# A change to a kernel

A Trainium2 kernel in raw Bass. Each change is traced through the code before it is run; then its result is given, and at the end why.

## The inputs

From the reference program:

~~~python
kernel_name = 'mk_early_fusion_embed_d1_tok_img512_r4_fb93b4'
~~~

The reference program's inputs, by name, type and shape:

~~~text
x: float32 [16, 1, 128, 128]
x_txt: int32 [16, 77]
mask_BS_f1_0: float32 [16, 77]
L0_tok_W1_w: float32 [128, 256]
L0_tok_W1_b: float32 [128]
L0_tok_W1_sw: float32 [128, 256]
L0_tok_W1_sb: float32 [128]
L0_tok_W2_w: float32 [128, 256]
L0_tok_W2_b: float32 [128]
L0_tok_W2_sw: float32 [128, 256]
L0_tok_W2_sb: float32 [128]
L0_tok_W3_w: float32 [128, 128]
L0_tok_W3_b: float32 [128]
L0_tok_eps_in1: float32 [256]
L0_tok_eps_out1: float32 [128]
L0_tok_eps_in2: float32 [256]
L0_tok_eps_out2: float32 [128]
L0_txt_item_emb: float32 [100001, 128]
L0_txt_pos_emb: float32 [200, 128]
L0_txt_Wq: float32 [4, 128, 128]
L0_txt_bq: float32 [4, 128]
L0_txt_Wk: float32 [4, 128, 128]
L0_txt_bk: float32 [4, 128]
L0_txt_Wv: float32 [4, 128, 128]
L0_txt_bv: float32 [4, 128]
L0_txt_Wo: float32 [4, 128, 128]
L0_txt_bo: float32 [4, 128]
L0_txt_ln1_g: float32 [4, 128]
L0_txt_ln1_b: float32 [4, 128]
L0_txt_ln2_g: float32 [4, 128]
L0_txt_ln2_b: float32 [4, 128]
L0_txt_W1: float32 [4, 128, 512]
L0_txt_b1: float32 [4, 512]
L0_txt_W2: float32 [4, 512, 128]
L0_txt_b2: float32 [4, 128]
L0_txt_lnf_g: float32 [128]
L0_txt_lnf_b: float32 [128]
L0_attn_w_qkv: float32 [384, 128]
L0_attn_b_qkv: float32 [384]
L0_attn_w_u: float32 [128, 128]
L0_attn_b_u: float32 [128]
L0_attn_w_out: float32 [128, 128]
L0_attn_b_out: float32 [128]
L0_ffn_gate_w: float32 [16, 128]
L0_ffn_expert_bias: float32 [16]
L0_ffn_shared_gate_up: float32 [256, 128]
L0_ffn_shared_down: float32 [128, 128]
L0_ffn_expert_gate_up: float32 [16, 256, 128]
L0_ffn_expert_down: float32 [16, 128, 128]
~~~

## The kernel

This version passes the check below. Parts that the changes do not touch are left out, as marked.

~~~python
from contextlib import ExitStack
import numpy as np
import concourse.bass as bass
from concourse import mybir
F32 = mybir.dt.float32
F32R = mybir.dt.float32r
BF16 = mybir.dt.bfloat16
I32 = mybir.dt.int32
U32 = mybir.dt.uint32
ALU = mybir.AluOpType
ACT = mybir.ActivationFunctionType
AX = mybir.AxisListType
P = 128
D = 128
B = 16
NH, HD = 8, 16
VW = HD + 1
LAYERS = 4
S_IMG, S_TXT = 64, 77
S_ALL = S_IMG + S_TXT
K_JOINT = S_ALL // 2 + 1
IMG_TILES = B * S_IMG // P
TXT_TOKENS = B * S_TXT
TXT_TILES = -(-TXT_TOKENS // P)
TILES = IMG_TILES + TXT_TILES
LAST_ROWS = TXT_TOKENS - (TXT_TILES - 1) * P
COLS = TILES * P
T0 = IMG_TILES * P
FF = 4
E = 16
CHUNK_TILES = 3
CHUNK = CHUNK_TILES * P
CHUNKS = TILES // CHUNK_TILES
EW = 3 * D
STAGE = 4
EPS = 1e-5
FAR = -1e30
Q_SCALE = 1.0 / np.sqrt(HD)
EXP_CAP = 30.0
IMG_GROUPS = [(0, 4), (4, 4)]
TXT_GROUPS = [(8, 4), (12, 3), (15, 3)]
ALL_GROUPS = IMG_GROUPS + TXT_GROUPS
NG = len(TXT_GROUPS)
NI = len(IMG_GROUPS)
NA = len(ALL_GROUPS)
OUT_GROUPS = [(0, 4), (8, 4), (4, 2), (12, 3), (6, 2), (15, 3)]
NO = len(OUT_GROUPS)
OUT_EARLY = 4
ROUTE_TILES = [t for t0, nt in OUT_GROUPS for t in range(t0, t0 + nt)]
ROUTE_PARTS = [(0, sum(nt for _, nt in OUT_GROUPS[:OUT_EARLY])), (sum(nt for _, nt in OUT_GROUPS[:OUT_EARLY]), TILES)]
LOGIT_BANKS, GATE_BANKS = (6, 4), (4, 5, 6, 7, 4, 5)
TXT_SPARE = {11: (8, 2, 2), 12: (10, 2, 2)}
ALL_SPARE = {22: (0, 2, 1), 23: (2, 2, 1), 24: (8, 2, 2), 25: (10, 2, 2), 30: (4, 2, 3), 31: (12, 2, 4), 32: (14, 1, 4)}
TOK_STEPS = {3: 0, 4: 1}
TOK_TILES = IMG_TILES // LAYERS
TXT_ADDS = len(TXT_SPARE) + 2
ADDS = TXT_ADDS + NG
SPARE_COL = NH * VW
QK_ORDER = [("T", 0), ("QK", 0), ("T", 1), ("V", 0), ("QK", 1), ("T", 2), ("V", 1), ("QK", 2), ("V", 2)]
FFN_ORDER = ([(0, 0), (0, 1), ("O", 2), ("T", 1), (0, 2), (0, 3), (1, 0), (1, 1), ("T", 2), (1, 2), (1, 3), ("W", 0),
              ("I", 0)]
             + [(2, f) for f in range(FF)] + [("W", 1), ("W", 2)])
JOINT_ORDER = [("T", 0), ("T", 1), ("QKU", 0), ("QKU", 1), ("T", 2), ("T", 3), ("QKU", 2), ("V", 0), ("T", 4), ("V", 1),
               ("QKU", 3), ("V", 2), ("QKU", 4), ("V", 3)]
Q_BANKS, K_BANKS, V_BANKS = (6, 4, 1), (7, 0, 2), (5, 4, 6, 7)
T1_BANKS, T2_BANKS = (2, 3, 2), (1, 0, 1)
OUT_BANKS = (0, 1, 2, 3, 5, 7)
HIDDEN_BANKS, W2_BANKS = (2, 3, 5, 6, 7), (4, 0, 1)
TOK_BANK = 5
C_ID, C_CAUSAL, C_JOINT, C_MASKL, C_HEAD, C_POS = 0, 128, 205, 276, 353, 361
C_IOTA = 489
C_ALL = 505
PAD_ROW = 96
V_G1, V_B1, V_BQ, V_BK, V_G2, V_B2, V_BF = 0, 1, 2, 3, 4, 5, 6
V_ALL = 10
R_BV, R_BO, R_B2 = 0, 128, 256
JV_BQ, JV_BK, JV_BU = 0, 1, 2
JR_BV, JR_BO, JR_W3B, JR_FG, JR_FB, JR_EB = 0, 128, 256, 384, 512, 640
JR_ALL = 656
class Unit:
    def __init__(self, nq, nk, qcol, kslot, vals, mask_l, mask_r, c_off, kexp_no):
        self.nq, self.nk, self.qcol, self.kslot, self.vals = nq, nk, qcol, kslot, vals
        self.mask_l, self.mask_r, self.c_off, self.kexp_no = mask_l, mask_r, c_off, kexp_no
ROUND = 2 * (E + 1)
ROUNDS = CHUNKS // 2
LAG = 4
def expert_steps(engine, step):
    for r in range(LAG):
        step(0, r)
    with engine.Fori(0, ROUNDS - 1) as c:
        for r in range(LAG, ROUND + LAG):
            step(c, r)
    for r in range(LAG, ROUND + LAG):
        step(ROUNDS - 1, r)
def taken(c, r):
    return r < ROUND or not isinstance(c, int)
def norm_no(l, k):
    return l * (2 * NG + 1) + k
class Passed:
    def __init__(self, l):
        self.l = l
    def __call__(self, k):
        return self.l * B + k
    def group(self, g):
        return self.l * (B // 4) + g
    def values(self):
        return self.l * 4 + 4
def build(nc, a, out):
    ctx = ExitStack()
    with ctx:
        def sb(name, shape, dt=F32):
            return ctx.enter_context(nc.sbuf_tensor(name, shape, dt))
        def sem(name):
            return ctx.enter_context(nc.semaphore(name))
        const = sb("const", [P, C_ALL])
        ident = const[:, C_ID:C_ID + P]
# ... lines 117 to 148 left out
        jrow = sb("jrow", [P, JR_ALL])
# ... lines 150 to 152 left out
        gateT = sb("gateT", [P, COLS], F32R)
        top8 = sb("top8", [P, TILES, 8])
        place = sb("place", [P, TILES, 8], U32)
        gsum = sb("gsum", [P, TILES])
# ... lines 157 to 159 left out
        def after_keys(k):
            n = TILES * E
            return kT[:, k * n:(k + 1) * n].rearrange("p (t e) -> p t e", t=TILES)
        aff, route, route2, route3 = (after_keys(k) for k in range(4))
        with ExitStack() as early:
            def sbe(name, shape, dt=F32):
                return early.enter_context(nc.sbuf_tensor(name, shape, dt))
# ... lines 167 to 203 left out
        gates = sb("gates", [P, TILES, 2 * E], F32R)
        ps = ctx.enter_context(nc.psum_tensor("ps", [P, 8, 512], F32))
# ... lines 206 to 218 left out
        hlo_sb = sem("hlo_sb")
# ... lines 220 to 272 left out
        lg_psum = sem("lg_psum")
        aff_sb = sem("aff_sb")
        gates_sb = sem("gates_sb")
        gT_psum = sem("gT_psum")
        gT_sb = sem("gT_sb")
# ... lines 278 to 286 left out
        def kview(slot, nk):
            return k_exp[:, slot, 0:NH * nk].rearrange("p (h k) -> p h k", h=NH)
        def text_units():
            return [Unit(S_TXT, S_TXT, T0 + b * S_TXT, kview(b % 2, S_TXT), v_txt[:, b],
                         mask_l_bf[0:PAD_ROW + 1, :], txt_mask[0:PAD_ROW + 1, b, :],
                         (b % 4) * S_TXT, b) for b in range(B)]
        def joint_units():
            units = []
            for b in range(B):
                keys = kview(b % 2, K_JOINT)
                units.append(Unit(S_IMG, S_IMG, b * S_IMG, keys, v_joint[:, b], ident_bf[0:S_IMG, :],
                                  txt_mask[0:S_IMG, 0, 0:S_IMG], (b % 2) * S_IMG, b))
                units.append(Unit(S_TXT, K_JOINT, T0 + b * S_TXT, keys, v_joint[:, b], ident_bf[0:S_TXT, :],
                                  joint_mask[0:S_TXT, :], 2 * S_IMG + (b % 2) * S_TXT, b))
            return units
        def scores_at(i, u):
            s = 2 * (i % 2)
            return ps[0:u.nq, s:s + 2, 0:4 * u.nk]
        def attend_pe(pe, units, at, kexp_at, spare, project, added, before=lambda i: None,
                      after=lambda i: None):
            n = len(units)
# ... lines 308 to 412 left out
        def spread_keys(slot, nk, parts):
            at, dst = 0, kview(slot, nk)
            for col, n in parts:
                last = nc.gpsimd.tensor_tensor(
                    dst[:, :, at:at + n], kT[:, col:col + n].unsqueeze(1).broadcast_to([P, NH, n]),
                    head_mask.unsqueeze(2).broadcast_to([P, NH, n]), ALU.mult)
                at += n
            last.then_inc(kexp_sb, 1)
        def tile_stats(t0, nt):
            for t in range(t0, t0 + nt):
                last = nc.vector.bn_stats(stats[:, t, :], x_tok[:, t, :])
            return last
        def norm_moments(dve, group, n):
            t0, nt = group
            dve.wait_ge(ln_stats, n)
            nc.vector.memset(wait_carrier[:], 0.0)
            for t in range(t0, t0 + nt):
                last = nc.vector.bn_aggr(mv[:, t, :], stats[:, t, :])
            last.then_inc(ln_mv, 1)
        def norm_apply(dve, group, n):
            t0, nt = group
            dve.wait_ge(ln_rstd, n)
            for t in range(t0, t0 + nt):
                last = nc.vector.tensor_scalar(x_norm[:, t, :], x_tok[:, t, :], mv[:, t, 0:1],
                                               rstd[:, t:t + 1], ALU.subtract, ALU.mult)
            last.then_inc(xn_ready, 1)
        def norm_root(pool, group, n):
            s = slice(group[0], group[0] + group[1])
            pool.wait_ge(ln_mv, n)
            nc.gpsimd.tensor_tensor(veps[:, s], mv[:, s, 1], eps_t[:, s], ALU.add).then_inc(ln_eps, 1)
            pool.wait_ge(ln_eps, n)
            nc.gpsimd.tensor_tensor(rstd[:, s], veps[:, s], half_t[:, s], ALU.pow).then_inc(ln_rstd, 1)
        def norm_transpose(pe, group, n, bank):
            t0, nt = group
            pe.wait_ge(xn_ready, n)
            for t in range(t0, t0 + nt):
                last = nc.tensor.transpose(ps[:, bank, (t - t0) * P:(t - t0 + 1) * P], x_norm[:, t, :], ident)
            last.then_inc(xT_psum, 1)
        def group_cols(group):
            return slice(group[0] * P, (group[0] + group[1]) * P)
        def bank_cols(bank, group, col=0):
            return ps[:, bank, col:col + group[1] * P].rearrange("p (t d) -> p t d", t=group[1])
        def project_tokens(weights, src, t0, nt, b, col=0):
            for t in range(t0, t0 + nt):
                last = nc.tensor.matmul(ps[:, b, col + (t - t0) * P:col + (t - t0 + 1) * P], src[:, t * P:(t + 1) * P],
                                        weights, start=True, stop=True)
            return last
        def row_of(r, n, rows=P):
            return r[0:rows].unsqueeze(1).broadcast_to([rows, n, r.shape[1]])
# ... lines 462 to 511 left out
        def _(pool):
# ... lines 513 to 515 left out
            for t in range(TXT_TILES):
                rows = P if t < TXT_TILES - 1 else LAST_ROWS
                pool.indirect_dma_start(
                    out=x_tok[0:rows, IMG_TILES + t, :], out_offset=None, in_=a["item_emb"],
                    in_offset=bass.IndirectOffsetOnAxis(ap=idx[0:rows, t:t + 1], axis=0)
                ).then_inc(s_gather[0 if t < 4 else 1 if t < 7 else 2], 16)
            nc.gpsimd.memset(eps_t[:], EPS).then_inc(s_zero, 1)
            nc.gpsimd.memset(half_t[:], -0.5).then_inc(s_zero, 1)
# ... lines 524 to 527 left out
            nc.gpsimd.memset(v_joint[:], 1.0).then_inc(s_zero, 1)
            nc.gpsimd.memset(gateT[:].bitcast(F32), 0.0).then_inc(s_zero, 1)
            pool.wait_ge(s_zero, 6)
            pool.wait_ge(s_const, 16)
            with pool.Fori(0, LAYERS) as l:
# ... lines 533 to 549 left out
                pool.wait_ge(tok_den, l + 1)
                nc.gpsimd.tensor_tensor(ratio_t[:], ratio_t[:], gate_t[:], ALU.mult).then_inc(tok_part, 1)
                pool.wait_ge(tok_part, l * 2 + 1)
                nc.gpsimd.tensor_tensor(ratio_t[:], ratio_t[:], inner_t[:], ALU.mult).then_inc(tok_part, 1)
                for g, (t0, nt) in enumerate(TXT_GROUPS):
                    pool.wait_ge(xn_ready, norm_no(l, NG + g + 1))
                    nc.gpsimd.tensor_tensor(x_tok[:, t0:t0 + nt, :], x_tok[:, t0:t0 + nt, :],
                                            row_of(row[:, R_B2:R_B2 + D], nt), ALU.add).then_inc(bias_added, 1)
                n = norm_no(l, 2 * NG + 1)
                pool.wait_ge(ln_mv, n)
# ... lines 560 to 565 left out
            for g, (t0, nt) in enumerate(TXT_GROUPS):
# ... lines 567 to 569 left out
                nc.gpsimd.tensor_tensor(x_norm[:, t0:t0 + nt, :], x_norm[:, t0:t0 + nt, :],
                                        row_of(jrow[:, JR_FG:JR_FG + D], nt), ALU.mult).then_inc(gained, 1)
                pool.wait_ge(gained, g)
                nc.gpsimd.tensor_tensor(x_tok[:, t0:t0 + nt, :], x_norm[:, t0:t0 + nt, :],
                                        row_of(jrow[:, JR_FB:JR_FB + D], nt), ALU.add).then_inc(txt_done, 1)
            for g, group in enumerate(TXT_GROUPS):
                norm_root(pool, group, base + g + 1)
            for b in range(B):
# ... lines 578 to 587 left out
                if b in (10, 11, 14, 15):
                    g = (10, 11, 14, 15).index(b)
                    s = group_cols(OUT_GROUPS[g])
                    pool.wait_ge(ctxT_sb, LAYERS * 4 + (4 if g < 2 else 6))
                    nc.gpsimd.tensor_tensor(uT[:, s], uT[:, s], ctxT[:, s], ALU.mult).then_inc(ctx_u, 1)
                if b in (14, 15):
                    norm_root(pool, OUT_GROUPS[b - 14], base + NG + b - 13)
                for e in range(max(b - 2, 0), b - 1 if b < B - 1 else E + 1):
                    if e in (15, 16):
                        norm_root(pool, OUT_GROUPS[e - 13], base + NG + e - 12)
                    if e == E:
                        pool.wait_ge(ctxT_sb, LAYERS * 4 + 8)
                        for g in (4, 5):
                            s = group_cols(OUT_GROUPS[g])
                            nc.gpsimd.tensor_tensor(uT[:, s], uT[:, s], ctxT[:, s], ALU.mult).then_inc(ctx_u, 1)
                    pool.wait_ge(whi_sb, e + 1)
                    nc.gpsimd.tensor_tensor(w_lo[:, e, :], w_stage[:, e % STAGE, :], w_hi[:, e, :].bitcast(F32),
                                            ALU.subtract).then_inc(wlo_sb, 1)
            for g, group in enumerate(OUT_GROUPS):
                if g < 2:
# ... lines 608 to 610 left out
                nc.gpsimd.tensor_tensor(h_lo[:, s], hT[:, s], h_hi[:, s].bitcast(F32),
                                        ALU.subtract).then_inc(hlo_sb, 1)
            def low_part(c, r):
                if taken(c, r):
                    pool.wait_ge(hghi_sb, c * ROUND + (r + 1))
                    if r >= 2:
                        pool.wait_ge(d_psum, c * ROUND + (r - 1))
                    nc.gpsimd.tensor_tensor(hg_lo[:, r % 2, :], hg_t[:, r % 2, :], hg_hi[:, r % 2, :].bitcast(F32),
                                            ALU.subtract).then_inc(hglo_sb, 1)
            expert_steps(pool, low_part)
        @block.scalar
        def _(act):
            act.dma_start(noise[:, 0:6], a["noise_cols"]).then_inc(s_noise, 16)
            act.dma_start(noise[:, 6:6 + 2 * D], a["noise_rows"].broadcast_to([P, 2 * D])).then_inc(s_noise, 16)
            act.dma_start(tok_w[:].rearrange("p m c o -> p (m c o)"), a["tok_w"]).then_inc(s_tokin, 16)
            act.dma_start(tok_sw[:].rearrange("p m c o -> p (m c o)"), a["tok_sw"]).then_inc(s_tokin, 16)
            act.dma_start(tok_w3[:], a["tok_w3"]).then_inc(s_tokin, 16)
            act.dma_start(tok_b[:], a["tok_b"]).then_inc(s_tokin, 16)
            act.dma_start(jrow[:], a["jrow"].broadcast_to([P, JR_ALL])).then_inc(s_joint, 16)
            act.dma_start(jw[:], a["jw"]).then_inc(s_joint, 16)
            act.dma_start(jvec[:], a["jvec"]).then_inc(s_joint, 16)
# ... lines 632 to 637 left out
            def text_ctx(g):
                w = 4 * S_TXT
                nc.scalar.activation(ctxT[:, T0 + g * w:T0 + (g + 1) * w], ps[:, 7, 0:w],
                                     ACT.Copy).then_inc(ctxT_sb, 1)
            def joint_ctx(g):
                wi, wt = 2 * S_IMG, 2 * S_TXT
                nc.scalar.activation(ctxT[:, g * wi:(g + 1) * wi], ps[:, 7, 0:wi], ACT.Copy)
                nc.scalar.activation(ctxT[:, T0 + g * wt:T0 + (g + 1) * wt], ps[:, 7, wi:wi + wt],
                                     ACT.Copy).then_inc(ctxT_sb, 1)
            def norm_out(group, n, bank, gain=None, shift=None):
                act.wait_ge(xT_psum, n)
                dst, src = hT[:, group_cols(group)], ps[:, bank, 0:group[1] * P]
                if gain is None:
                    ins = nc.scalar.activation(dst, src, ACT.Copy)
                else:
                    ins = nc.scalar.activation(dst, src, ACT.Identity, bias=shift, scale=gain)
                ins.then_inc(hT_sb, 1)
# ... lines 655 to 665 left out
                def text_beside(i):
                    if i == 16:
                        norm_out(TXT_GROUPS[0], l * (2 * NG) + (NG + 1), T2_BANKS[0],
                                 vec[:, V_G2:V_G2 + 1], vec[:, V_B2:V_B2 + 1])
                    if i == 5:
                        act.wait_ge(tok_cap, l + 1)
                        nc.scalar.activation(exp_t[:], cap_t[:], ACT.Exp).then_inc(tok_exp, 1)
# ... lines 673 to 701 left out
            def tanh_context(groups):
                for group in groups:
                    s = group_cols(group)
                    nc.scalar.activation(hT[:, s], ctxT[:, s], ACT.Tanh, scale=0.5).then_inc(tanh_ctx, 1)
            def joint_beside(i):
                if i in (19, 27):
                    act.wait_ge(ctxT_sb, LAYERS * 4 + (4 if i == 19 else 6))
                if i in (19, 20, 27, 28):
                    g = (19, 20, 27, 28).index(i)
# ... lines 711 to 716 left out
                if i >= 2 and i % 2 == 0:
                    e = i // 2 - 1
                    act.wait_ge(s_expert[e % STAGE], 16 * (e // STAGE + 1))
                    nc.scalar.activation(w_hi[:, e, :], w_stage[:, e % STAGE, :], ACT.Copy).then_inc(whi_sb, 1)
            attend_act(act, joint_units(), lambda k: LAYERS * B + k, joint_ctx, joint_beside)
            act.wait_ge(s_zero, 6)
            nc.scalar.activation(table_carrier[:], eps_t[0:1, 0:1], ACT.Sigmoid)
            def affinities(part):
                r0, r1 = ROUTE_PARTS[part]
                act.wait_ge(lg_psum, part + 1)
                nc.scalar.activation(kT[:, r0 * E:r1 * E], ps[:, LOGIT_BANKS[part], r0 * E:r1 * E],
                                     ACT.Sigmoid).then_inc(aff_sb, 1)
            def high_part(g):
                s = group_cols(OUT_GROUPS[g])
                act.wait_ge(hT_sb, base + NA + g + 1)
                nc.scalar.activation(h_hi[:, s], hT[:, s], ACT.Copy).then_inc(hhi_sb, 1)
            for g in range(2, OUT_EARLY):
                norm_out(OUT_GROUPS[g], base + NA + g + 1, OUT_BANKS[g])
# ... lines 735 to 737 left out
            for g in range(OUT_EARLY, NO):
                norm_out(OUT_GROUPS[g], base + NA + g + 1, OUT_BANKS[g])
            affinities(1)
            for g in range(OUT_EARLY, NO):
                high_part(g)
            nc.scalar.activation(table_carrier[:], eps_t[0:1, 0:1], ACT.Silu)
            def take_gates():
                for g, group in enumerate(OUT_GROUPS):
                    act.wait_ge(gT_psum, g + 1)
                    nc.scalar.activation(gateT[0:2 * E, group_cols(group)], ps[0:2 * E, GATE_BANKS[g], 0:group[1] * P],
                                         ACT.Copy).then_inc(gT_sb, 1)
            def expert_act(c, r):
                if taken(c, r):
                    act.wait_ge(g_psum, c * ROUND + (r + 1))
                    if r >= 2:
                        act.wait_ge(su_sb, c * ROUND + (r - 1))
                    nc.scalar.activation(silu_t[:, r % 2, :], ps[:, r % 2, 0:CHUNK], ACT.Silu).then_inc(silu_sb, 1)
                    if r == 0:
                        take_gates()
                if r >= 1 and taken(c, r - 1):
                    j = r - 1
                    act.wait_ge(hg_sb, c * ROUND + (j + 1))
                    if j >= 2:
                        act.wait_ge(d_psum, c * ROUND + (j - 1))
                    nc.scalar.activation(hg_hi[:, j % 2, :], hg_t[:, j % 2, :], ACT.Copy).then_inc(hghi_sb, 1)
                if r >= 3 and (r - 3) % (E + 1) == E:
                    k = (r - 3) // (E + 1)
                    act.wait_ge(d_psum, c * ROUND + (k + 1) * (E + 1))
                    nc.scalar.activation(oT_t[:], ps[:, 6 + k % 2, 0:CHUNK], ACT.Copy).then_inc(oT_sb, 1)
            expert_steps(act, expert_act)
        @block.tensor
        def _(pe):
            pe.wait_ge(s_const, 16)
            pe.wait_ge(s_masks, 1)
            with pe.Fori(0, LAYERS) as l:
                pe.wait_ge(s_wqkv, l * 16 + 16)
                def values(j):
                    if j == 1:
                        pe.wait_ge(q_sb, l * NG + 2)
                        pe.wait_ge(hT_sb, l * (2 * NG) + 2)
                    for b in range(4 * j, 4 * j + 4):
                        col = T0 + b * S_TXT
                        last = nc.tensor.matmul(ps[0:S_TXT, V_BANKS[j], (b % 4) * D:(b % 4 + 1) * D],
                                                hT[:, col:col + S_TXT], w_qkv_t[:, 2 * D:3 * D],
                                                start=True, stop=True)
                    last.then_inc(v_psum, 1)
# ... lines 784 to 799 left out
                def added(i):
                    if i in TOK_STEPS:
                        pe.wait_ge(tok_taken, l * 3 + (TOK_STEPS[i] + 1))
                    else:
                        pe.wait_ge(x_upd, l * ADDS + (1 + list(TXT_SPARE).index(i)))
                def project(i):
                    if i in TOK_STEPS:
# ... lines 807 to 822 left out
                def project_second(i):
                    if i == 1:
                        values(3)
                    if i == 16:
                        pe.wait_ge(ctxT_sb, l * 4 + 3)
                        project_tokens(w_o_t[:], ctxT, TXT_GROUPS[1][0], TXT_GROUPS[1][1], 0).then_inc(wo_psum, 1)
                def hidden(g, f):
                    (t0, nt), j = TXT_GROUPS[g], g * FF + f
                    pe.wait_ge(hT_sb, l * (2 * NG) + (NG + g + 1))
                    if j >= 5:
                        pe.wait_ge(gelu_sb, l * (NG * FF) + (j - 4))
                    nc.tensor.matmul(ps[:, HIDDEN_BANKS[j % 5], 0:nt * P], w_1_t[:, f * D:(f + 1) * D],
                                     hT[:, t0 * P:(t0 + nt) * P], start=True, stop=True).then_inc(w1_psum, 1)
                def hidden_first(i):
                    if i == 16:
                        norm_transpose(pe, TXT_GROUPS[0], norm_no(l, NG + 1), T2_BANKS[0])
                    if i == 17:
                        pe.wait_ge(s_w1, l * 16 + 16)
                        hidden(0, 0)
# ... lines 842 to 870 left out
            def joint_values(j):
                pe.wait_ge(hT_sb, hbase + (3, 4, 4, 5)[j])
                for b in range(4 * j, 4 * j + 4):
                    s = slice((b % 4) * D, (b % 4 + 1) * D)
                    nc.tensor.matmul(ps[0:S_IMG, 1 + j, s], hT[:, b * S_IMG:(b + 1) * S_IMG],
                                     jw[:, 2 * D:3 * D], start=True, stop=True)
                    col = T0 + b * S_TXT
                    last = nc.tensor.matmul(ps[S_IMG:K_JOINT, 1 + j, s], hT[:, col:col + K_JOINT - S_IMG],
                                            jw[:, 2 * D:3 * D], start=True, stop=True)
                last.then_inc(v_psum, 1)
# ... lines 881 to 900 left out
            def added_joint(i):
                pe.wait_ge(x_joint, 1 + list(ALL_SPARE).index(i))
            def project_joint(i):
                t0, nt, gated_groups = ALL_SPARE[i]
                pe.wait_ge(gated_sb, gated_groups)
                project_tokens(jw[:, 4 * D:5 * D], uT, t0, nt, 6, SPARE_COL).then_inc(wo_psum, 1)
            def transpose_early(i):
                if i in (32, 33):
                    g = i - 32
                    norm_transpose(pe, OUT_GROUPS[g], base + NG + g + 1, OUT_BANKS[g])
            attend_pe(pe, joint_units(), Passed(LAYERS), lambda k: LAYERS * B + k, ALL_SPARE, project_joint,
                      added_joint, after=transpose_early)
            def logits(part):
                r0, r1 = ROUTE_PARTS[part]
                for r in range(r0, r1):
                    t = ROUTE_TILES[r]
                    last = nc.tensor.matmul(ps[:, LOGIT_BANKS[part], r * E:(r + 1) * E], hT[:, t * P:(t + 1) * P],
                                            w_gate[:], start=True, stop=True)
                last.then_inc(lg_psum, 1)
            for g in range(2, OUT_EARLY):
                norm_transpose(pe, OUT_GROUPS[g], base + NG + g + 1, OUT_BANKS[g])
            pe.wait_ge(gated_sb, NO)
            for g in (4, 5):
                t0, nt = OUT_GROUPS[g]
                project_tokens(jw[:, 4 * D:5 * D], uT, t0, nt, 4 if g == 4 else 5).then_inc(wo_psum, 1)
            pe.wait_ge(s_gate, 16)
            pe.wait_ge(hT_sb, hbase + NA + OUT_EARLY)
            logits(0)
            for g in (4, 5):
                norm_transpose(pe, OUT_GROUPS[g], base + NG + g + 1, OUT_BANKS[g])
            pe.wait_ge(hT_sb, hbase + NA + NO)
            logits(1)
            def transpose_gates():
                for g, (t0, nt) in enumerate(OUT_GROUPS):
                    if g in (0, OUT_EARLY):
                        pe.wait_ge(gates_sb, 1 if g == 0 else 2)
                    if g >= OUT_EARLY:
                        pe.wait_ge(gT_sb, g + 1 - OUT_EARLY)
                    for k in range(nt):
                        r = ROUTE_TILES.index(t0 + k)
                        last = nc.tensor.transpose(ps[0:2 * E, GATE_BANKS[g], k * P:(k + 1) * P],
                                                   gates[:, r, :].bitcast(F32), ident)
                    last.then_inc(gT_psum, 1)
                pe.wait_ge(gT_sb, NO)
            pe.wait_ge(hlo_sb, NO)
            pe.wait_ge(wlo_sb, E + 1)
            def split_product(dst, w, e, x_hi, x_lo, start=True, stop=True):
                nc.tensor.matmul(dst, w_lo[:, e, w * D:(w + 1) * D], x_hi, start=start, stop=False)
                nc.tensor.matmul(dst, w_hi[:, e, w * D:(w + 1) * D], x_hi, start=False, stop=False)
                return nc.tensor.matmul(dst, w_hi[:, e, w * D:(w + 1) * D], x_lo, start=False, stop=stop)
            def expert_pe(c, r):
                k, e = divmod(r, E + 1)
                if taken(c, r):
                    tok = slice((2 * c + k) * CHUNK, (2 * c + k + 1) * CHUNK) if isinstance(c, int) else \
                        bass.ds(c * (2 * CHUNK) + k * CHUNK, CHUNK)
                    if r >= 2:
                        pe.wait_ge(silu_sb, c * ROUND + (r - 1))
                    split_product(ps[:, r % 2, 0:CHUNK], 0, e, h_hi[:, tok], h_lo[:, tok]).then_inc(g_psum, 1)
                    if r >= 2:
                        pe.wait_ge(su_sb, c * ROUND + (r - 1))
                    split_product(ps[:, 2 + r % 2, 0:CHUNK], 1, e, h_hi[:, tok], h_lo[:, tok]).then_inc(up_psum, 1)
                    if r == 0:
                        transpose_gates()
                    if e < E:
                        if r >= 2:
                            pe.wait_ge(hg_sb, c * ROUND + (r - 1))
                        nc.tensor.matmul(ps[:, 4 + r % 2, 0:CHUNK], select[:, e, :], gateT[:, tok],
                                         start=True, stop=True).then_inc(gb_psum, 1)
                if r >= 2 and taken(c, r - 2):
                    j = r - 2
                    kj, ej = divmod(j, E + 1)
                    pe.wait_ge(hglo_sb, c * ROUND + (j + 1))
                    if ej == 0 and kj >= 1:
                        pe.wait_ge(final_sb, c * 2 + kj)
                    split_product(ps[:, 6 + kj % 2, 0:CHUNK], 2, ej, hg_hi[:, j % 2, :], hg_lo[:, j % 2, :],
                                  start=(ej == 0), stop=(ej == E)).then_inc(d_psum, 1)
                if r >= 4 and (r - 4) % (E + 1) == E:
                    kj = (r - 4) // (E + 1)
                    pe.wait_ge(oT_sb, c * 2 + (kj + 1))
                    for t in range(CHUNK_TILES):
                        last = nc.tensor.transpose(ps[:, 6 + kj, t * P:(t + 1) * P],
                                                   oT_t[:, t * P:(t + 1) * P], ident)
                    last.then_inc(oT_psum, 1)
            expert_steps(pe, expert_pe)
        @block.vector
        def _(dve):
            chain = [0]
            def link(ins):
                chain[0] += 1
                ins.then_inc(s_dve, 1)
                dve.wait_ge(s_dve, chain[0])
# ... lines 992 to 1042 left out
            def take_stats(tiles, n, group_done):
                dve.wait_ge(x_upd, n)
                last = tile_stats(*tiles)
                if group_done:
                    last.then_inc(ln_stats, 1)
            def tokenize(i, l):
                if i in (3, 4):
                    k = i - 3
                    dve.wait_ge(tok_psum, l * 3 + (k + 1))
                    for m, dst in enumerate((gate_t, inner_t)):
                        last = nc.vector.tensor_scalar(dst[:, k * P:(k + 1) * P],
                                                       ps[:, 6, SPARE_COL + m * P:SPARE_COL + (m + 1) * P],
                                                       tok_bn[:, m:m + 1], None, ALU.add)
                    last.then_inc(tok_taken, 1)
                if i == 4:
                    dve.wait_ge(tok_taken, l * 3 + 2)
                    nc.vector.tensor_scalar(cap_t[:], gate_t[:], EXP_CAP, None, ALU.min).then_inc(tok_cap, 1)
            def image_mid(l):
                dve.wait_ge(tok_exp, l + 1)
                nc.vector.scalar_tensor_tensor(ratio_t[:], exp_t[:], 2.0, exp_t[:], ALU.add, ALU.mult).then_inc(tok_num, 1)
                dve.wait_ge(tok_num, l + 1)
                nc.vector.tensor_scalar(exp_t[:], ratio_t[:], 2.0, None, ALU.add).then_inc(tok_den, 1)
                dve.wait_ge(tok_den, l + 1)
                nc.vector.reciprocal(cap_t[:], exp_t[:]).then_inc(tok_rec, 1)
                dve.wait_ge(tok_rec, l + 1)
                dve.wait_ge(tok_part, l * 2 + 2)
                nc.vector.tensor_tensor(mid_t[:], ratio_t[:], cap_t[:], ALU.mult).then_inc(tok_mid, 1)
            def image_out(l):
                dve.wait_ge(tok_psum, l * 3 + 3)
# ... lines 1072 to 1086 left out
            def image_apply(l):
                dve.wait_ge(ln_rstd, norm_no(l, 2 * NG + 1))
                for t in range(TOK_TILES):
                    last = nc.vector.tensor_scalar(x_norm[:, bass.ds(l * TOK_TILES + t, 1), :],
                                                   img_t[:, t:t + 1, :], img_mv[:, t, 0:1],
                                                   img_rstd[:, t:t + 1], ALU.subtract, ALU.mult)
                last.then_inc(xn_ready, 1)
            with dve.Fori(0, LAYERS) as l:
                dve.wait_ge(s_row, l * 16 + 16)
                dve.wait_ge(s_vec, l * 16 + 16)
                def take_values(j):
                    dve.wait_ge(v_psum, l * 4 + (j + 1))
                    nc.vector.tensor_tensor(
                        v_txt[0:S_TXT, 4 * j:4 * j + 4, :, 0:HD],
                        ps[0:S_TXT, V_BANKS[j], :].rearrange("p (b h w) -> p b h w", b=4, w=HD),
                        row[0:S_TXT, R_BV:R_BV + D].rearrange("p (h w) -> p h w", w=HD).unsqueeze(1)
                        .broadcast_to([S_TXT, 4, NH, HD]), ALU.add).then_inc(v_sb, 1)
                for what, g in QK_ORDER:
                    if what == "QK":
# ... lines 1106 to 1112 left out
                def second_norm(k):
                    return norm_no(l, NG + k)
                def text_beside(i):
                    if i == 1:
                        take_values(3)
                    tokenize(i, l)
                    add_context(i)
# ... lines 1120 to 1166 left out
            def joint_q(g):
                group = ALL_GROUPS[g]
                dve.wait_ge(q_psum, LAYERS * NG + g + 1)
                nc.vector.tensor_scalar(qT[:, group_cols(group)], ps[:, 5, 0:group[1] * P],
                                        jvec[:, JV_BQ:JV_BQ + 1], float(Q_SCALE), ALU.add, ALU.mult
                                        ).then_inc(q_sb, 1)
# ... lines 1173 to 1180 left out
            def joint_moments(g):
                if g >= 1:
                    dve.wait_ge(txt_done, g)
                tile_stats(*TXT_GROUPS[g]).then_inc(ln_stats, 1)
                norm_moments(dve, TXT_GROUPS[g], base + g + 1)
# ... lines 1186 to 1192 left out
            for what, j in JOINT_ORDER:
# ... lines 1194 to 1198 left out
                nc.vector.tensor_tensor(
                    v_joint[0:K_JOINT, 4 * j:4 * j + 4, :, 0:HD],
                    ps[0:K_JOINT, 1 + j, :].rearrange("p (b h w) -> p b h w", b=4, w=HD),
                    jrow[0:K_JOINT, JR_BV:JR_BV + D].rearrange("p (h w) -> p h w", w=HD).unsqueeze(1)
                    .broadcast_to([K_JOINT, 4, NH, HD]), ALU.add).then_inc(v_sb, 1)
            out_base = base + NG
            def gate_context(g):
                s = group_cols(OUT_GROUPS[g])
                dve.wait_ge(tanh_ctx, g + 1)
                dve.wait_ge(ctx_u, g + 1)
                nc.vector.scalar_tensor_tensor(uT[:, s], hT[:, s], 1.0, uT[:, s], ALU.add, ALU.mult
                                               ).then_inc(gated_sb, 1)
            def join(t0, nt, src):
                return nc.vector.scalar_tensor_tensor(x_tok[:, t0:t0 + nt, :], src, 0.5, x_tok[:, t0:t0 + nt, :],
                                                      ALU.mult, ALU.add)
# ... lines 1214 to 1240 left out
                join(t0, nt, bank_cols(g, group)).then_inc(x_joint, 1)
                dve.wait_ge(x_joint, k)
                tile_stats(t0, nt).then_inc(ln_stats, 1)
                norm_moments(dve, group, out_base + g + 1)
            for g in (4, 5):
                norm_apply(dve, OUT_GROUPS[g], out_base + g + 1)
            def routing(part):
                r0, r1 = ROUTE_PARTS[part]
                m, nt = slice(r0, r1), r1 - r0
                dve.wait_ge(aff_sb, part + 1)
                link(nc.vector.tensor_tensor(route[:, m], aff[:, m], row_of(jrow[:, JR_EB:JR_EB + E], nt), ALU.add))
                for r in range(r0, r1):
                    last = nc.vector.max(top8[:, r, :], route[:, r, :])
                link(last)
                for r in range(r0, r1):
                    last = nc.vector.max_index(place[:, r, :], top8[:, r, :], route[:, r, :])
                link(last)
                for k in range(3):
                    last = nc.vector.tensor_tensor(
                        (route, route2, route3)[k][:, m], row_of(const[:, C_IOTA:C_IOTA + E], nt),
                        place[:, m, k:k + 1].broadcast_to([P, nt, E]), ALU.is_equal)
                link(last)
                link(nc.vector.tensor_tensor(route[:, m], route[:, m], route2[:, m], ALU.add))
                link(nc.vector.tensor_tensor(route[:, m], route[:, m], route3[:, m], ALU.add))
                link(nc.vector.tensor_tensor(aff[:, m], aff[:, m], route[:, m], ALU.mult))
                link(nc.vector.tensor_reduce(gsum[:, m], aff[:, m], AX.X, ALU.add))
                link(nc.vector.tensor_scalar(gsum[:, m], gsum[:, m], 1e-9, None, ALU.add))
                link(nc.vector.reciprocal(gsum[:, m], gsum[:, m]))
                link(nc.vector.tensor_tensor(aff[:, m], aff[:, m],
                                             gsum[:, m].unsqueeze(2).broadcast_to([P, nt, E]), ALU.mult))
                link(nc.vector.tensor_copy(gates[:, m, 0:E], aff[:, m]))
                nc.vector.tensor_tensor(gates[:, m, E:2 * E], aff[:, m], gates[:, m, 0:E].bitcast(F32),
                                        ALU.subtract).then_inc(gates_sb, 1)
            routing(0)
            routing(1)
            nc.vector.memset(wait_carrier[:], 0.0).then_inc(final_sb, 1)
            def expert_dve(c, r):
                if taken(c, r):
                    dve.wait_ge(up_psum, c * ROUND + (r + 1))
                    dve.wait_ge(silu_sb, c * ROUND + (r + 1))
                    shared = r % (E + 1) == E
                    if shared:
                        dve.wait_ge(hglo_sb, c * ROUND + (r - 1))
                    nc.vector.tensor_tensor((hg_t if shared else su_t)[:, r % 2, :], silu_t[:, r % 2, :],
                                            ps[:, 2 + r % 2, 0:CHUNK], ALU.mult).then_inc(su_sb, 1)
                    if shared:
                        dve.wait_ge(su_sb, c * ROUND + (r + 1))
                        nc.vector.memset(wait_carrier[:], 0.0).then_inc(hg_sb, 1)
                    else:
                        dve.wait_ge(gb_psum, c * (2 * E) + (r - r // (E + 1) + 1))
                        dve.wait_ge(su_sb, c * ROUND + (r + 1))
                        if r >= 2:
                            dve.wait_ge(hglo_sb, c * ROUND + (r - 1))
                        nc.vector.tensor_tensor(hg_t[:, r % 2, :], su_t[:, r % 2, :],
                                                ps[:, 4 + r % 2, 0:CHUNK], ALU.mult).then_inc(hg_sb, 1)
                if r >= 4 and (r - 4) % (E + 1) == E:
                    k = (r - 4) // (E + 1)
                    dve.wait_ge(oT_psum, c * 2 + (k + 1))
                    t0 = c * (2 * CHUNK_TILES) + k * CHUNK_TILES
                    xs = x_tok[:, slice(t0, t0 + CHUNK_TILES) if isinstance(c, int) else bass.ds(t0, CHUNK_TILES), :]
                    nc.vector.tensor_tensor(
                        xs, xs, ps[:, 6 + k, 0:CHUNK].rearrange("p (t d) -> p t d", t=CHUNK_TILES),
                        ALU.add).then_inc(final_sb, 1)
            expert_steps(dve, expert_dve)
_NAMES = ["const", "tokens", "tokens_end", "noise_cols", "noise_rows", "tok_w", "tok_sw", "tok_w3", "tok_b", "patches",
          "pad_row", "pad_col", "pos", "item_emb", "w_qkv", "w_o", "w_1", "w_2", "vec", "row", "jw", "jvec",
          "jrow", "w_exp", "w_gate"]
def constants():
# ... lines 1309 to 1322 left out
    c[:, C_POS:C_POS + D] = np.tile(pe, (P // S_IMG, 1))
    return c
def kernel(**inputs):
# ... lines 1326 to 1328 left out
    def t(name):
        return f[name]
    def halves(w):
        return w.T.reshape(2, P, D).transpose(1, 0, 2)
    def col(name, n=1):
        return t(name).reshape(n, P).T
# ... lines 1335 to 1374 left out
    for name in _NAMES:
        v = np.ascontiguousarray(arrays[name])
        given["in_" + name] = v
        aps[name] = nc.dram_tensor("in_" + name, v.shape, mybir.dt.from_np(v.dtype), kind="ExternalInput").ap()
    out = nc.dram_tensor("out_tokens", (COLS, D), F32, kind="ExternalOutput").ap()
# ... lines 1380 to 1383 left out
~~~

## The check

Each version is built for the chip and then run in the instruction-level simulator with its race detector on. The run must end, and the outputs must be finite and agree with the reference within bounds. A version can fail by a data race, a semaphore race, a deadlock, NaN or inf, wrong values, a read of memory that it has not written, or a refusal by the build. The simulator fills memory that was never written with NaN and refuses most reads of bytes that still belong to an earlier tile.

## Change 1, to the kernel above

~~~diff
--- before.py
+++ after.py
@@ -48,7 +48,7 @@
 OUT_EARLY = 4
 ROUTE_TILES = [t for t0, nt in OUT_GROUPS for t in range(t0, t0 + nt)]
 ROUTE_PARTS = [(0, sum(nt for _, nt in OUT_GROUPS[:OUT_EARLY])), (sum(nt for _, nt in OUT_GROUPS[:OUT_EARLY]), TILES)]
-LOGIT_BANKS, GATE_BANKS = (6, 4), (4, 5, 6, 7, 4, 5)
+LOGIT_BANKS, GATE_BANKS = (6, 4), (4, 5, 6, 7, 7, 7)
 TXT_SPARE = {11: (8, 2, 2), 12: (10, 2, 2)}
 ALL_SPARE = {22: (0, 2, 1), 23: (2, 2, 1), 24: (8, 2, 2), 25: (10, 2, 2), 30: (4, 2, 3), 31: (12, 2, 4), 32: (14, 1, 4)}
 TOK_STEPS = {3: 0, 4: 1}
@@ -84,13 +84,14 @@
 ROUND = 2 * (E + 1)
 ROUNDS = CHUNKS // 2
 LAG = 4
+HEAD = 13
 def expert_steps(engine, step):
-    for r in range(LAG):
+    for r in range(HEAD):
         step(0, r)
     with engine.Fori(0, ROUNDS - 1) as c:
-        for r in range(LAG, ROUND + LAG):
+        for r in range(HEAD, ROUND + HEAD):
             step(c, r)
-    for r in range(LAG, ROUND + LAG):
+    for r in range(HEAD, ROUND + LAG):
         step(ROUNDS - 1, r)
 def taken(c, r):
     return r < ROUND or not isinstance(c, int)
@@ -741,11 +742,10 @@
             for g in range(OUT_EARLY, NO):
                 high_part(g)
             nc.scalar.activation(table_carrier[:], eps_t[0:1, 0:1], ACT.Silu)
-            def take_gates():
-                for g, group in enumerate(OUT_GROUPS):
-                    act.wait_ge(gT_psum, g + 1)
-                    nc.scalar.activation(gateT[0:2 * E, group_cols(group)], ps[0:2 * E, GATE_BANKS[g], 0:group[1] * P],
-                                         ACT.Copy).then_inc(gT_sb, 1)
+            def take_gates(g):
+                act.wait_ge(gT_psum, g + 1)
+                nc.scalar.activation(gateT[0:2 * E, group_cols(OUT_GROUPS[g])],
+                                     ps[0:2 * E, GATE_BANKS[g], 0:OUT_GROUPS[g][1] * P], ACT.Copy).then_inc(gT_sb, 1)
             def expert_act(c, r):
                 if taken(c, r):
                     act.wait_ge(g_psum, c * ROUND + (r + 1))
@@ -753,13 +753,16 @@
                         act.wait_ge(su_sb, c * ROUND + (r - 1))
                     nc.scalar.activation(silu_t[:, r % 2, :], ps[:, r % 2, 0:CHUNK], ACT.Silu).then_inc(silu_sb, 1)
                     if r == 0:
-                        take_gates()
+                        for g in range(OUT_EARLY):
+                            take_gates(g)
                 if r >= 1 and taken(c, r - 1):
                     j = r - 1
                     act.wait_ge(hg_sb, c * ROUND + (j + 1))
                     if j >= 2:
                         act.wait_ge(d_psum, c * ROUND + (j - 1))
                     nc.scalar.activation(hg_hi[:, j % 2, :], hg_t[:, j % 2, :], ACT.Copy).then_inc(hghi_sb, 1)
+                if isinstance(c, int) and c == 0 and r in (10, 12):
+                    take_gates(OUT_EARLY + (r - 10) // 2)
                 if r >= 3 and (r - 3) % (E + 1) == E:
                     k = (r - 3) // (E + 1)
                     act.wait_ge(d_psum, c * ROUND + (k + 1) * (E + 1))
@@ -930,19 +933,14 @@
                 norm_transpose(pe, OUT_GROUPS[g], base + NG + g + 1, OUT_BANKS[g])
             pe.wait_ge(hT_sb, hbase + NA + NO)
             logits(1)
-            def transpose_gates():
-                for g, (t0, nt) in enumerate(OUT_GROUPS):
-                    if g in (0, OUT_EARLY):
-                        pe.wait_ge(gates_sb, 1 if g == 0 else 2)
-                    if g >= OUT_EARLY:
-                        pe.wait_ge(gT_sb, g + 1 - OUT_EARLY)
-                    for k in range(nt):
-                        r = ROUTE_TILES.index(t0 + k)
-                        last = nc.tensor.transpose(ps[0:2 * E, GATE_BANKS[g], k * P:(k + 1) * P],
-                                                   gates[:, r, :].bitcast(F32), ident)
-                    last.then_inc(gT_psum, 1)
-                pe.wait_ge(gT_sb, NO)
-            pe.wait_ge(hlo_sb, NO)
+            def transpose_gates(g):
+                t0, nt = OUT_GROUPS[g]
+                for k in range(nt):
+                    r = ROUTE_TILES.index(t0 + k)
+                    last = nc.tensor.transpose(ps[0:2 * E, GATE_BANKS[g], k * P:(k + 1) * P],
+                                               gates[:, r, :].bitcast(F32), ident)
+                last.then_inc(gT_psum, 1)
+            pe.wait_ge(hlo_sb, OUT_EARLY)
             pe.wait_ge(wlo_sb, E + 1)
             def split_product(dst, w, e, x_hi, x_lo, start=True, stop=True):
                 nc.tensor.matmul(dst, w_lo[:, e, w * D:(w + 1) * D], x_hi, start=start, stop=False)
@@ -950,6 +948,9 @@
                 return nc.tensor.matmul(dst, w_hi[:, e, w * D:(w + 1) * D], x_lo, start=False, stop=stop)
             def expert_pe(c, r):
                 k, e = divmod(r, E + 1)
+                if r == ROUND:
+                    pe.wait_ge(gT_sb, NO)
+                    pe.wait_ge(hlo_sb, NO)
                 if taken(c, r):
                     tok = slice((2 * c + k) * CHUNK, (2 * c + k + 1) * CHUNK) if isinstance(c, int) else \
                         bass.ds(c * (2 * CHUNK) + k * CHUNK, CHUNK)
@@ -960,7 +961,11 @@
                         pe.wait_ge(su_sb, c * ROUND + (r - 1))
                     split_product(ps[:, 2 + r % 2, 0:CHUNK], 1, e, h_hi[:, tok], h_lo[:, tok]).then_inc(up_psum, 1)
                     if r == 0:
-                        transpose_gates()
+                        pe.wait_ge(gates_sb, 1)
+                        pe.wait_ge(aff_sb, 2)
+                        for g in range(OUT_EARLY):
+                            transpose_gates(g)
+                        pe.wait_ge(gT_sb, OUT_EARLY)
                     if e < E:
                         if r >= 2:
                             pe.wait_ge(hg_sb, c * ROUND + (r - 1))
@@ -974,6 +979,11 @@
                         pe.wait_ge(final_sb, c * 2 + kj)
                     split_product(ps[:, 6 + kj % 2, 0:CHUNK], 2, ej, hg_hi[:, j % 2, :], hg_lo[:, j % 2, :],
                                   start=(ej == 0), stop=(ej == E)).then_inc(d_psum, 1)
+                if isinstance(c, int) and c == 0 and r in (9, 11):
+                    g = OUT_EARLY + (r - 9) // 2
+                    pe.wait_ge(gates_sb, 2)
+                    pe.wait_ge(gT_sb, g)
+                    transpose_gates(g)
                 if r >= 4 and (r - 4) % (E + 1) == E:
                     kj = (r - 4) // (E + 1)
                     pe.wait_ge(oT_sb, c * 2 + (kj + 1))
@@ -1244,35 +1254,43 @@
                 norm_moments(dve, group, out_base + g + 1)
             for g in (4, 5):
                 norm_apply(dve, OUT_GROUPS[g], out_base + g + 1)
-            def routing(part):
+            def routing(part, stage):
                 r0, r1 = ROUTE_PARTS[part]
                 m, nt = slice(r0, r1), r1 - r0
-                dve.wait_ge(aff_sb, part + 1)
-                link(nc.vector.tensor_tensor(route[:, m], aff[:, m], row_of(jrow[:, JR_EB:JR_EB + E], nt), ALU.add))
-                for r in range(r0, r1):
-                    last = nc.vector.max(top8[:, r, :], route[:, r, :])
-                link(last)
-                for r in range(r0, r1):
-                    last = nc.vector.max_index(place[:, r, :], top8[:, r, :], route[:, r, :])
-                link(last)
-                for k in range(3):
-                    last = nc.vector.tensor_tensor(
-                        (route, route2, route3)[k][:, m], row_of(const[:, C_IOTA:C_IOTA + E], nt),
-                        place[:, m, k:k + 1].broadcast_to([P, nt, E]), ALU.is_equal)
-                link(last)
-                link(nc.vector.tensor_tensor(route[:, m], route[:, m], route2[:, m], ALU.add))
-                link(nc.vector.tensor_tensor(route[:, m], route[:, m], route3[:, m], ALU.add))
-                link(nc.vector.tensor_tensor(aff[:, m], aff[:, m], route[:, m], ALU.mult))
-                link(nc.vector.tensor_reduce(gsum[:, m], aff[:, m], AX.X, ALU.add))
-                link(nc.vector.tensor_scalar(gsum[:, m], gsum[:, m], 1e-9, None, ALU.add))
-                link(nc.vector.reciprocal(gsum[:, m], gsum[:, m]))
-                link(nc.vector.tensor_tensor(aff[:, m], aff[:, m],
-                                             gsum[:, m].unsqueeze(2).broadcast_to([P, nt, E]), ALU.mult))
-                link(nc.vector.tensor_copy(gates[:, m, 0:E], aff[:, m]))
-                nc.vector.tensor_tensor(gates[:, m, E:2 * E], aff[:, m], gates[:, m, 0:E].bitcast(F32),
-                                        ALU.subtract).then_inc(gates_sb, 1)
-            routing(0)
-            routing(1)
+                if stage == 0:
+                    dve.wait_ge(aff_sb, part + 1)
+                    link(nc.vector.tensor_tensor(route[:, m], aff[:, m], row_of(jrow[:, JR_EB:JR_EB + E], nt), ALU.add))
+                    for r in range(r0, r1):
+                        last = nc.vector.max(top8[:, r, :], route[:, r, :])
+                    link(last)
+                if stage == 1:
+                    for r in range(r0, r1):
+                        last = nc.vector.max_index(place[:, r, :], top8[:, r, :], route[:, r, :])
+                    link(last)
+                if stage == 2:
+                    for k in range(3):
+                        last = nc.vector.tensor_tensor(
+                            (route, route2, route3)[k][:, m], row_of(const[:, C_IOTA:C_IOTA + E], nt),
+                            place[:, m, k:k + 1].broadcast_to([P, nt, E]), ALU.is_equal)
+                    link(last)
+                if stage == 3:
+                    link(nc.vector.tensor_tensor(route[:, m], route[:, m], route2[:, m], ALU.add))
+                    link(nc.vector.tensor_tensor(route[:, m], route[:, m], route3[:, m], ALU.add))
+                if stage == 4:
+                    link(nc.vector.tensor_tensor(aff[:, m], aff[:, m], route[:, m], ALU.mult))
+                    link(nc.vector.tensor_reduce(gsum[:, m], aff[:, m], AX.X, ALU.add))
+                if stage == 5:
+                    link(nc.vector.tensor_scalar(gsum[:, m], gsum[:, m], 1e-9, None, ALU.add))
+                    link(nc.vector.reciprocal(gsum[:, m], gsum[:, m]))
+                if stage == 6:
+                    link(nc.vector.tensor_tensor(aff[:, m], aff[:, m],
+                                                 gsum[:, m].unsqueeze(2).broadcast_to([P, nt, E]), ALU.mult))
+                if stage == 7:
+                    link(nc.vector.tensor_copy(gates[:, m, 0:E], aff[:, m]))
+                    nc.vector.tensor_tensor(gates[:, m, E:2 * E], aff[:, m], gates[:, m, 0:E].bitcast(F32),
+                                            ALU.subtract).then_inc(gates_sb, 1)
+            for stage in range(8):
+                routing(0, stage)
             nc.vector.memset(wait_carrier[:], 0.0).then_inc(final_sb, 1)
             def expert_dve(c, r):
                 if taken(c, r):
@@ -1293,6 +1311,8 @@
                             dve.wait_ge(hglo_sb, c * ROUND + (r - 1))
                         nc.vector.tensor_tensor(hg_t[:, r % 2, :], su_t[:, r % 2, :],
                                                 ps[:, 4 + r % 2, 0:CHUNK], ALU.mult).then_inc(hg_sb, 1)
+                if isinstance(c, int) and c == 0 and 1 <= r <= 8:
+                    routing(1, r - 1)
                 if r >= 4 and (r - 4) % (E + 1) == E:
                     k = (r - 4) // (E + 1)
                     dve.wait_ge(oT_psum, c * 2 + (k + 1))
~~~

### Trace

1. Hunks in order.
 - `GATE_BANKS` entries for groups 4 and 5 become 7 and 7 (were 4 and 5).
 - `HEAD = 13`: prologue r=0..12, loop r=13..46, tail r=13..37.
 - ACT: `take_gates(g)` handles one group; groups 0..3 at r=0, groups 4 and 5 at head r=10 and r=12 (reads bank 7, writes gateT, increments gT_sb).
 - PE: `transpose_gates(g)`; the start wait drops from hlo_sb 6 to 4; waits gT_sb 6 and hlo_sb 6 move to r=34; at r=0 waits gates_sb 1, aff_sb 2, four transposes, gT_sb 4; groups 4 and 5 at head r=9 and r=11.
 - DVE: routing is cut into 8 stages; part 0 stays up front, part 1 goes to head r=1..8 (kT views, top8, place, gsum, gates, s_dve, gates_sb).

2. Constants. TXT_TOKENS = 1232, TXT_TILES = 10, TILES = 18, CHUNKS = 6, ROUNDS = 3, ROUND = 34, NO = 6. ROUTE_PARTS is (0,13),(13,18). The early groups cover tiles 0-3, 8-11, 4-5 and 12-14; the late ones cover 6-7 and 15-17.

3. Does the re-split loop cover every step once? Head: 0..12. Loop with c=0 gives global 13..46, c=1 gives 47..80. Tail with c=2 gives 68+13=81 up to 68+37=105. The union is 0..105 without gap. In the tail `taken(2, r)` is false from r=34, so new work ends at global 101, and the rest drains. Parity r%2 is kept because 34 is even.

4. Do formulas hold for r=34..46 in the loop? Previously r reached only 37. At r=46, `divmod(46, 17)` gives k=2, e=12; tok starts at c*768+768, for c=1 ending at 1920, within 2304. gb_psum: `c * (2 * E) + (r - r // (E + 1) + 1)` gives c*32+45, and by then one round of 32 plus 13 have been made. Down part: j=44 gives kj=2, ej=10, bank 6. The final_sb wait occurs at j=34 only, with value c*2+2, i.e. chunk 2c is joined. `(r - 3) % 17 == 16` hits 19 and 36; `(r - 4) % 17 == 16` hits 20 and 37. None is in the head, each once per loop trip and tail. The next would be 53 and 54, beyond 46. The indices are sound.

5. Does PE read h_hi or h_lo too early with hlo_sb 4? Steps 0..33 take chunks 0 and 1, tiles 0..5, from groups 0 and 2. Pool increments hlo_sb in OUT_GROUPS order, so 4 covers groups 0..3. Chunk 2 starts at r=34, after `pe.wait_ge(hlo_sb, NO)`. That line stands before the matmuls of the step, so tiles 6 and up are covered.

6. Same question for gateT. Chunks 0 and 1 need groups 0 and 2; `pe.wait_ge(gT_sb, OUT_EARLY)` at r=0 precedes the first gb matmul. ACT's late takes write columns 768..1023 and 1920..2303, disjoint from reads below column 768. At r=34 gT_sb 6 is required.

7. What did the removed hlo_sb 6 also protect? It followed `high_part(5)`, which comes after `affinities(1)` on ACT, the reader of bank 4. Group 0 now transposes into bank 4 after `pe.wait_ge(aff_sb, 2)`; bank 6, read by affinities(0), is covered by the same value. Banks 5 and 7 held transposes of OUT groups 4 and 5; `pe.wait_ge(hT_sb, hbase + NA + NO)` before logits(1) covers norm_out's reads. Banks 0..3 are likewise covered by hT_sb. Whether su_t or hg_t share bytes with anything Pool still reads for groups 4 and 5 depends on omitted allocations; no printed line shows such an alias.

8. Bank 7 in sequence. Group 3 is transposed at r=0 and taken (gT_sb 4, waited). Group 4 at r=9 waits gT_sb>=4; group 5 at r=11 waits gT_sb>=5, after ACT's read of group 4. The next writer is the down product of chunk 1, j=17, at r=19, before the r=34 wait. Is ACT's read of group 5 ordered before it? PE waits hglo_sb>=18; Pool made that after hghi_sb 18; ACT made that at r=18, behind take_gates(5) at r=12. The Trainium skill describes ScalarE as a strict FIFO, and increments attached to engine instructions fire on completion; this code also rests on it in `joint_ctx`, where only the second activation increments. The chain orders the two accesses.

9. Do transposes at r=9 and r=11 disturb the accumulation open in bank 6 for chunk 0? The skill gives the zero region as one 2 KiB bank times quadrants. Bank 7 is separate, and chunk 1 later begins with start=True. Bank 6 held group 2's gates, taken before gT_sb 4. No clash.

10. Deadlock at r=9. PE first issues g, up, gb for 9 and down j=7 (hglo_sb 8, from DVE r=7). It then waits gates_sb 2. DVE stage 7 follows its r=8 step, which needs up_psum 9, silu_sb 9, gb_psum 9 and hglo_sb 7; all come from PE steps up to 8 and from ACT silu(8) and hg_hi(6). gates_sb reaches 2.

11. Deadlock at r=11. PE waits gT_sb 5 at the end of the step. ACT r=10 needs g_psum 11 (PE r=10), su_sb 9, hg_sb 10 (DVE r=9), d_psum 8 (PE r=9), gT_psum 5 (issued at r=9). All are available. ACT r=12 needs g_psum 13 from PE r=12, issued after group 5's transposes, and gT_psum 6; PE r=12 needs silu_sb 11 and hg_sb 11. There is no cycle.

12. r=0. PE waits gates_sb 1: DVE has routing(0) before any expert step, needing only aff_sb 1. aff_sb 2 needs lg_psum 2, already issued. ACT silu(0) then four takes match gT_psum 1..4. DVE r=0 then gets gb_psum 1. For c=0, wlo_sb 17 is independent of these.

13. Routing part 1. Stage 0 waits aff_sb 2. The slices m = 13..17 are disjoint from part 0. Each stage ends with `link`, so the same-engine read after write keeps its wait, stage to stage. chain[0] counts in Python, and the calls sit only in the unrolled head with `isinstance(c, int) and c == 0`; the Fori body has none, and the tail has c=2. Stage 6 reads gsum after stage 5's reciprocal link. Stage order is unchanged.

14. Tile to gate slot: group 4 reads ROUTE indices 13,14, group 5 reads 15..17, all written by part 1; early groups use 0..12. Transpose widths 256 and 384 match the ACT reads.

15. final_sb's first increment now comes before routing(1). PE's first use is r=19, value 1, protecting chunk 1's bank 7, handled in step 8. Each of gates_sb, gT_sb, gT_psum and aff_sb has one incrementing engine, in order, and cumulative waits.

16. Weighing: the riskiest new access is the write of bank 7 by chunk 1's down product, with no direct gT_sb wait; `pe.wait_ge(hglo_sb, c * ROUND + (j + 1))` closes it through Pool and ACT. The bank 4 reuse is closed by `pe.wait_ge(aff_sb, 2)`. Remaining doubt lies in hidden buffer aliases. The forecast is that the check will be passed.

Verdict before the run: it passes the check (chance of passing: 88 in 100).

### Result

The version passed the check.

## Why change 1 passed

A near version failed with a data race:

~~~text
PsumBankConflict: PSUM bank conflict (core 0): PE WRITE(ps) and the earlier Activation READ(ps) both use PSUM bank 4, partitions 0-31, and nothing orders them: the earlier instruction is Activation instruction #376 and engine PE is only synchronized with Activation instructions through #375.
Prior Instruction I-1340 : ACT Activation wait:S[lg_psum]>=2 out=[dt.float32@kT_set+208:[[2304, 128], [1, 80]]] in=[dt.float32@ps_set+2256:[[4096, 128], [1, 80]], 0, 1, 0] func=ActivationFunctionType.Sigmoid  update:S[aff_sb]++1
[cut]
~~~

From that version to this one:

~~~diff
--- before.py
+++ after.py
@@ -963,4 +963,5 @@
                     if r == 0:
                         pe.wait_ge(gates_sb, 1)
+                        pe.wait_ge(aff_sb, 2)
                         for g in range(OUT_EARLY):
                             transpose_gates(g)
~~~

The change could most easily have broken at PSUM bank 4. `affinities(1)` on ACT reads the part 1 logits there, since `LOGIT_BANKS[1]` is 4, and `transpose_gates(0)` on PE writes there, since `GATE_BANKS[0]` is 4.

The passing kernel had `pe.wait_ge(hlo_sb, NO)` before the experts. Its last increments depend on `high_part(4)` and `high_part(5)`, which ACT issues after `affinities(1)`. The change lowers that wait to `OUT_EARLY`, and `gates_sb` at 1 depends only on part 0. `pe.wait_ge(aff_sb, 2)` restores the order directly, because `affinities(1)` makes the second increment.

The near version lacks only this line. Its message names the Sigmoid that waits `lg_psum` >= 2 and reads `ps_set+2256`: 4*512 + 13*16 = 2256, 80 columns, which is bank 4, part 1. PE was synchronized only through #375. That is likely `norm_out` of group 5, the instruction before it, covered by `pe.wait_ge(hT_sb, hbase + NA + NO)`.

The rule that PE and ACT need ordering on one bank and quadrant comes from both the message and the Trainium skill's PSUM page, which calls the overlap a hardware error. A chip run of either version: not run.

The trace in hindsight. The forecast was right. Step 7 decided it: it asked what the removed wait protected and closed bank 4 with `aff_sb` 2.

One false step, 13: "Each stage ends with `link`". Stages 0 to 6 do; stage 7 ends with an increment of `gates_sb` and no link. Nothing is lost, since PE's wait for `gates_sb` 2 orders its reader.

The recounted loop split (0..105), gb count (45) and bank 7 chain (`hglo_sb` 18) agree with the code. Step 7 left aliases in omitted allocations open; the pass settles for the simulator that none shows as a race there.

To carry over. When a semaphore wait is lowered or moved later so that work can start earlier, list every access it ordered indirectly, including another engine's reads of a reused PSUM bank, and find the line that now orders each.
